# A change to a kernel

A Trainium2 kernel in raw Bass. Each change is traced through the code before it is run; then its result is given, and at the end why.

## The inputs

From the reference program:

~~~python
kernel_name = 'mk_cond_resid_d2_seqx_r2_b44e0b'
_drawn_inputs = setup_inputs
def setup_inputs(seed: int=0):
    np.random.seed(seed)
    _w = jnp.asarray
    def _rec_inputs():
        import jax
        import jax.numpy as jnp
        _rk = jax.random.key(seed)
        x = -0.000125 + 0.9999 * jax.random.normal(jax.random.fold_in(_rk, 1), (8, 512, 2048), jnp.float32)
        _lenS = 512 - jax.random.randint(jax.random.fold_in(_rk, 7), (8,), 0, max(1, 512 // 4) + 1, jnp.int32)
        _lenS2 = 512 - jax.random.randint(jax.random.fold_in(_rk, 8), (8,), 0, max(1, 512 // 4) + 1, jnp.int32)
        itok_B_3_7 = jax.random.randint(jax.random.fold_in(_rk, 11), (8,), 3, 8, jnp.int32)
        itok_B_0_15 = jax.random.randint(jax.random.fold_in(_rk, 12), (8,), 0, 16, jnp.int32)
        return (x, itok_B_3_7, itok_B_0_15)
    x, itok_B_3_7, itok_B_0_15 = _rec_inputs()
    def _L0_cond_setup():
        import jax, jax.numpy as jnp
        import numpy as np
        RANK = 16
        ALPHA = 16.0
        SCALING = ALPHA / RANK
        N_ADAPTERS = 8
        IN_F = 2048
        OUT_F = 2048
        BATCH = 4
        SEQ = 1024
        key = jax.random.key(seed)
        kx, ka, kb, ki = jax.random.split(key, 4)
        x = jax.random.normal(kx, (BATCH, SEQ, IN_F), dtype=jnp.float32)
        A = jax.random.normal(ka, (N_ADAPTERS, OUT_F, RANK), dtype=jnp.float32) * 0.02
        B = jax.random.normal(kb, (N_ADAPTERS, RANK, IN_F), dtype=jnp.float32) * 0.02
        adapter_ids = jax.random.randint(ki, (BATCH,), 0, N_ADAPTERS, dtype=jnp.int32)
        return {'x': x, 'A': A, 'B': B, 'adapter_ids': adapter_ids}
    _L0_cond_all = _L0_cond_setup()
    _L0_cond_in = {k: v for k, v in _L0_cond_all.items() if k in ('A', 'B')}
    del _L0_cond_all
    def _L1_cond_setup():
        import jax, jax.numpy as jnp
        import numpy as np
        SCALING = 16.0 / 16
        key = jax.random.key(seed)
        k1, k2, k3, k4, k5 = jax.random.split(key, 5)
        B, S, D_IN, D_OUT, R, N_ADPT = (8, 1024, 2048, 2048, 16, 16)
        x = jax.random.normal(k1, (B, S, D_IN), dtype=jnp.float32)
        adapter_indices = jax.random.randint(k2, (B,), 0, N_ADPT, dtype=jnp.int32)
        W = jax.random.normal(k3, (D_IN, D_OUT), dtype=jnp.float32) * 0.02
        lora_A = jax.random.normal(k4, (N_ADPT, D_IN, R), dtype=jnp.float32) * 0.02
        lora_B = jax.random.normal(k5, (N_ADPT, R, D_OUT), dtype=jnp.float32) * 0.02
        return {'x': x, 'adapter_indices': adapter_indices, 'W': W, 'lora_A': lora_A, 'lora_B': lora_B}
    _L1_cond_all = _L1_cond_setup()
    _L1_cond_in = {k: v for k, v in _L1_cond_all.items() if k in ('W', 'lora_A', 'lora_B')}
    del _L1_cond_all
    return {'x': x, 'itok_B_3_7': itok_B_3_7, 'itok_B_0_15': itok_B_0_15, 'L0_cond_A': _L0_cond_in['A'], 'L0_cond_B': _L0_cond_in['B'], 'L1_cond_W': _L1_cond_in['W'], 'L1_cond_lora_A': _L1_cond_in['lora_A'], 'L1_cond_lora_B': _L1_cond_in['lora_B']}
def setup_inputs(seed=0):
    import zlib
    import numpy as np
    out = dict(_drawn_inputs(seed))
    spreads = {}
    factors = {}
    for name, (base, spread) in spreads.items():
        noise = np.random.default_rng([zlib.crc32(name.encode()), seed]).standard_normal(out[name].shape)
        drawn = base * np.exp(spread * noise) if base else spread * noise
        out[name] = jnp.asarray(drawn.astype(out[name].dtype))
    for name, factor in factors.items():
        out[name] = (out[name] * factor).astype(out[name].dtype)
    return out
~~~

## The kernel

This version passes the check below.

~~~python
from contextlib import ExitStack
import concourse.bass as bass
from concourse import mybir
F32 = mybir.dt.float32
F32R = mybir.dt.float32r
I32 = mybir.dt.int32
ALU = mybir.AluOpType
P = 128
def lora_residual_program(nc, xT, ids0, ids1, A0, A0n, B0, W, A1, B1, yT):
    NB = ids0.shape[1]
    NA0, R, D = A0.shape
    NA1 = B1.shape[0]
    C = D // P
    N = xT.shape[3]
    HALF = C // 2
    REP = P // R
    BANDS = 4
    BAND = P // BANDS
    X0 = 6 + 2 * C // (N // P)
    LEAD = 9
    with ExitStack() as ctx:
        def sb(name, shape, dt=F32):
            return ctx.enter_context(nc.sbuf_tensor(name, shape, dt))
        def pb(name, shape):
            return ctx.enter_context(nc.psum_tensor(name, shape, F32))
        def sem(name):
            return ctx.enter_context(nc.semaphore(name))
        h_hi = [sb(f"h_hi{i}", [P, C, N], F32R) for i in range(2)]
        h_lo = [sb(f"h_lo{i}", [P, C, N], F32R) for i in range(2)]
        w_raw = [sb(f"w_raw{i}", [P, C + 1, P]) for i in range(2)]
        w_hi = [sb(f"w_hi{i}", [P, C + 1, P], F32R) for i in range(2)]
        w_lo = [sb(f"w_lo{i}", [P, C, P], F32R) for i in range(2)]
        xh = [sb(f"xh{i}", [P, 2, N]) for i in range(2)]
        b_raw = sb("b_raw", [P, C, R])
        a1_raw = sb("a1_raw", [P, C, R])
        a0_raw = sb("a0_raw", [P, C, R])
        lr_stk = [sb(f"lr_stk{i}", [P, 2, 2, 2, 2, R], F32R) for i in range(2)]
        a0_stk = [sb(f"a0_stk{i}", [P, 2, REP, R], F32R) for i in range(2)]
        g_hi = sb("g_hi", [P, 2, 2, 2, R], F32R)
        g_lo = sb("g_lo", [P, 2, 2, 2, R], F32R)
        a_raw = [sb(f"a_raw{i}", [P, 2 * P]) for i in range(2)]
        a_stk = [sb(f"a_stk{i}", [P, 2 * P], F32R) for i in range(2)]
        bx_stk = sb("bx_stk", [P, N], F32R)
        xr_stk = sb("xr_stk", [P, N], F32R)
        y_out = [sb(f"y_out{i}", [P, N]) for i in range(2)]
        ids = sb("ids", [1, 2, NB], I32)
        y_ps = [pb(f"y_ps{i}", [P, N]) for i in range(2)]
        hd_ps = pb("hd_ps", [P, 2, N])
        lr_ps = pb("lr_ps", [P, N])
        g_ps = pb("g_ps", [P, 2 * R])
        ids_loaded = sem("ids_loaded")
        w_loaded = [sem(f"w_loaded{i}") for i in range(2)]
        x0_loaded = [sem(f"x0_loaded{i}") for i in range(X0)]
        x_loaded = [sem(f"x_loaded{i}") for i in range(2)]
        a_loaded = [sem(f"a_loaded{i}") for i in range(2)]
        b_loaded = sem("b_loaded")
        a1_loaded = sem("a1_loaded")
        a0_loaded = sem("a0_loaded")
        y_stored = [sem(f"y_stored{i}") for i in range(2)]
        w_hi_done = sem("w_hi_done")
        w_lo_done = sem("w_lo_done")
        main_done = sem("main_done")
        y_hi_added = sem("y_hi_added")
        y_done = sem("y_done")
        lr_hi_done = sem("lr_hi_done")
        x0_hi_done = sem("x0_hi_done")
        x0_lo_done = sem("x0_lo_done")
        x_hi_done = sem("x_hi_done")
        prep_mm_done = sem("prep_mm_done")
        a_hi_done = sem("a_hi_done")
        a_lo_done = sem("a_lo_done")
        x_joined = sem("x_joined")
        hd_done = sem("hd_done")
        h_added = sem("h_added")
        h_hi_done = sem("h_hi_done")
        lo_done = sem("lo_done")
        g_hi_done = sem("g_hi_done")
        g_lo_done = sem("g_lo_done")
        bx_hi_done = sem("bx_hi_done")
        bx_lo_done = sem("bx_lo_done")
        bx_done = sem("bx_done")
        xr_done = sem("xr_done")
        xr_hi_done = sem("xr_hi_done")
        xr_lo_done = sem("xr_lo_done")
        xr_stacked = sem("xr_stacked")
        lr_zeroed = sem("lr_zeroed")
        x0_raw = [xh[i // 2][:, i % 2, :] for i in range(4)]
        x0_raw += [w_raw[u][:, i:i + N // P, :].rearrange("p c n -> p (c n)")
                   for u in range(2) for i in range(0, C, N // P)]
        x0_raw += [y[:, :] for y in y_out]
        assert len(x0_raw) == X0
        def x0_split_count(c):
            return (lambda done: (done, c // 2 + 1))((x0_lo_done, lo_done)[c % 2])
        block = ctx.enter_context(nc.Block())
        def two(chunk):
            return bass.ds(chunk, 2)
        @block.sync
        def _(sp):
            def load_x0(c):
                if c >= X0:
                    sp.wait_ge(*x0_split_count(c - X0))
                sp.dma_start(x0_raw[c % X0], xT[c // 2, :, c % 2, :]).then_inc(x0_loaded[c % X0], 16)
            sp.dma_start(ids[:, 0, :], ids0).then_inc(ids_loaded, 16)
            sp.dma_start(ids[:, 1, :], ids1).then_inc(ids_loaded, 16)
            for c in range(4):
                load_x0(c)
            sp.wait_ge(ids_loaded, 32)
            def id0(b):
                return sp.value_load(ids[0:1, 0, bass.ds(b, 1)], min_val=0, max_val=NA0 - 1)
            def id1(b):
                return sp.value_load(ids[0:1, 1, bass.ds(b, 1)], min_val=0, max_val=NA1 - 1)
            def rows_rep(dst, src):
                return dst, src.unsqueeze(0).broadcast_to([REP, R, src.shape[-1]])
            def load_w(b, j, u, a1, first=False):
                if not first:
                    sp.wait_ge(w_lo_done, b * C + j - 1)
                sp.dma_start(w_raw[u][:, 0:C, :], W[bass.ds(j, 1), :, :, :].rearrange("a p c n -> (a p) c n")
                             ).then_inc(w_loaded[u], 16)
                dst, src = rows_rep(w_raw[u][:, C, :], B1[bass.ds(a1, 1), :, bass.ds(j * P, P)]
                                    .rearrange("a r n -> (a r) n"))
                sp.dma_start(dst, src).then_inc(w_loaded[u], 16)
            def load_x(bp, j, u):
                sp.wait_ge(lo_done, bp * C + j - 1)
                sp.dma_start(xh[u][:, :, :], xT[bass.ds(bp * HALF + j, 1), :, :, :]
                             .rearrange("a p c n -> (a p) c n")).then_inc(x_loaded[u], 16)
            def load_a(bp, k, u, a0, first=False):
                if not first:
                    sp.wait_ge(a_lo_done, bp * HALF + k - 1)
                dst, src = rows_rep(a_raw[u][:, :], A0[bass.ds(a0, 1), :, bass.ds(k * 2 * P, 2 * P)]
                                    .rearrange("a r n -> (a r) n"))
                sp.dma_start(dst, src).then_inc(a_loaded[u], 16)
            def load_low_rank(bp, a0, a1, first=False):
                if not first:
                    sp.wait_ge(prep_mm_done, bp * HALF)
                for dst, src, a, loaded in ((b_raw, B0, a0, b_loaded), (a1_raw, A1, a1, a1_loaded),
                                            (a0_raw, A0n, a0, a0_loaded)):
                    sp.dma_start(dst[:, :, :], src[bass.ds(a, 1), :, :, :].rearrange("a p c r -> (a p) c r")
                                 ).then_inc(loaded, 16)
            def store_y(s, u):
                sp.wait_ge(y_done, s + 1)
                sp.dma_start(yT[bass.ds(s, 1), :, :].rearrange("a p n -> (a p) n"), y_out[u][:, :]
                             ).then_inc(y_stored[u], 16)
            for u in range(2):
                sp.sem_inc(y_stored[u], 1)
            a0, a1 = id0(0), id1(0)
            load_low_rank(0, a0, a1, first=True)
            for c in range(4, C):
                load_x0(c)
            for u in range(2):
                load_a(0, u, u, a0, first=True)
            for u in range(2):
                sp.wait_ge(*x0_split_count(4 + (u + 1) * C // (N // P) - 1))
                load_w(0, u, u, a1, first=True)
            load_w(0, 2, 0, a1)
            for u in range(2):
                load_a(0, 2 + u, u, a0)
            load_w(0, 3, 1, a1)
            with sp.Fori(2, HALF // 2) as kk:
                for u in range(2):
                    load_a(0, 2 * kk + u, u, a0)
            def batch(b, prep=True, first=False):
                a1_now = id1(b)
                if prep:
                    a0, a1 = id0(b + 1), id1(b + 1)
                    load_low_rank(b + 1, a0, a1)
                def slot(jj, u, kind):
                    j = 2 * jj + u
                    if not (first and isinstance(j, int) and j < 4):
                        load_w(b, j, u, a1_now)
                    if kind == "x":
                        load_x(b + 1, j, u)
                    elif kind == "h":
                        load_a(b + 1, j - HALF, u, a0)
                    if not (first and isinstance(j, int) and j < 3):
                        store_y(b * C + j - 3, 1 - u)
                ahead = 2 if first else 0
                for jj in range(ahead):
                    for u in range(2):
                        slot(jj, u, "x")
                if prep:
                    with sp.Fori(ahead, HALF // 2) as jj:
                        for u in range(2):
                            slot(jj, u, "x")
                    with sp.Fori(HALF // 2, HALF) as jj:
                        for u in range(2):
                            slot(jj, u, "h")
                else:
                    with sp.Fori(0, HALF) as jj:
                        for u in range(2):
                            slot(jj, u, None)
            batch(0, first=True)
            with sp.Fori(1, NB - 1) as b:
                batch(b)
            batch(NB - 1, prep=False)
            for s in range(NB * C - 3, NB * C):
                store_y(s, s % 2)
            for u in range(2):
                sp.wait_ge(y_stored[u], 16 * (NB * C // 2) + 1)
        @block.scalar
        def _(act):
            def split_w(s, u, first=False):
                act.wait_ge(w_loaded[u], (s - u) * 16 + 32)
                if not first:
                    act.wait_ge(main_done, s)
                act.copy(w_hi[u][:, :, :], w_raw[u][:, :, :]).then_inc(w_hi_done, 1)
            def low_rank_split(bp, j, u, first=False):
                if not first:
                    act.wait_ge(prep_mm_done, bp * HALF + j - 1)
                for which, (raw, loaded) in enumerate(((b_raw, b_loaded), (a1_raw, a1_loaded))):
                    act.wait_ge(loaded, bp * 16 + 16)
                    act.copy(lr_stk[u][:, :, which, :, 0, :],
                             raw[:, two(2 * j), :].unsqueeze(2).broadcast_to([P, 2, 2, R]))
                act.wait_ge(a0_loaded, bp * 16 + 16)
                act.copy(a0_stk[u][:, :, :, :],
                         a0_raw[:, two(2 * j), :].unsqueeze(2).broadcast_to([P, 2, REP, R])
                         ).then_inc(lr_hi_done, 1)
            def x0_step(j):
                for c in (2 * j, 2 * j + 1):
                    act.wait_ge(x0_loaded[c % X0], 16 * (c // X0 + 1))
                    act.copy(h_hi[0][:, c, :], x0_raw[c % X0]).then_inc(x0_hi_done, 1)
                low_rank_split(0, j, j % 2, first=(j < 2))
            def x_step(bp, par, j, u):
                low_rank_split(bp, j, u)
                act.wait_ge(x_loaded[u], ((bp - 1) * HALF + j - u) * 8 + 16)
                act.copy(h_hi[par][:, two(2 * j), :], xh[u][:, :, :]).then_inc(x_hi_done, 1)
            def bx_split(bp):
                act.wait_ge(prep_mm_done, (bp + 1) * HALF)
                act.copy(bx_stk[0:P // 2, :], lr_ps[0:P // 2, :]).then_inc(bx_hi_done, 1)
                act.copy(g_hi[:, 1, :, :, :].rearrange("p d s r -> p d (s r)"),
                         g_ps[:, :].unsqueeze(1).broadcast_to([P, 2, 2 * R])).then_inc(g_hi_done, 1)
                act.wait_ge(bx_lo_done, bp + 1)
                act.copy(bx_stk[P // 2:P, :], bx_stk[0:P // 2, :].bitcast(F32)).then_inc(bx_done, 1)
            def a_split(bp, j, u, first=False):
                n = bp * HALF + j - HALF
                act.wait_ge(a_loaded[u], (n - u) * 8 + 16)
                if not first:
                    act.wait_ge(hd_done, n - 1)
                act.copy(a_stk[u][:, :], a_raw[u][:, :]).then_inc(a_hi_done, 1)
            def h_split(bp, par, j, u):
                k = j - HALF
                act.wait_ge(h_added, bp * HALF + k + 1)
                act.copy(h_hi[par][:, two(2 * k), :], xh[u][:, :, :]).then_inc(h_hi_done, 1)
            def xr_split(b):
                act.wait_ge(xr_done, b + 1)
                act.copy(xr_stk[P // 2:P, :], lr_ps[P // 2:P, :]).then_inc(xr_hi_done, 1)
                act.wait_ge(xr_lo_done, b + 1)
                act.copy(xr_stk[0:P // 2, :], xr_stk[P // 2:P, :].bitcast(F32)).then_inc(xr_stacked, 1)
            for j in range(HALF):
                x0_step(j)
            a_split(0, HALF, 0, first=True)
            a_split(0, HALF + 1, 1, first=True)
            split_w(0, 0, first=True)
            bx_split(0)
            split_w(1, 1, first=True)
            h_split(0, 0, HALF, 0)
            a_split(0, HALF + 2, 0)
            h_split(0, 0, HALF + 1, 1)
            xr_split(0)
            with act.Fori(HALF // 2 + 1, HALF - 1) as jj:
                for u in range(2):
                    a_split(0, 2 * jj + u + 1, 1 - u)
                    h_split(0, 0, 2 * jj + u, u)
            a_split(0, C - 1, 1)
            for u in range(2):
                h_split(0, 0, C - 2 + u, u)
            def batch(b, par, prep=True, first=False):
                def x_slot(j, u, w_split=True):
                    if w_split:
                        split_w(b * C + j + 1, 1 - u)
                    x_step(b + 1, 1 - par, j, u)
                if not first:
                    xr_split(b)
                    if prep:
                        act.wait_ge(xr_lo_done, b + 1)
                if not prep:
                    split_w(b * C + 1, 1)
                    with act.Fori(1, HALF) as jj:
                        for u in range(2):
                            split_w(b * C + 2 * jj + u, u)
                    return
                if first:
                    x_slot(0, 0, w_split=False)
                    x_slot(1, 1)
                with act.Fori(1 if first else 0, HALF // 2) as jj:
                    for u in range(2):
                        x_slot(2 * jj + u, u)
                bx_split(b + 1)
                with act.Fori(HALF // 2, HALF) as jj:
                    for u in range(2):
                        j = 2 * jj + u
                        a_split(b + 1, j, u)
                        split_w(b * C + j + 1, 1 - u)
                        h_split(b + 1, 1 - par, j, u)
            batch(0, 0, first=True)
            batch(1, 1)
            with act.Fori(1, NB // 2 - 1) as pair:
                for par in range(2):
                    batch(2 * pair + par, par)
            batch(NB - 2, 0)
            batch(NB - 1, 1, prep=False)
        @block.vector
        def _(dve):
            def split_w(s, u):
                dve.wait_ge(w_hi_done, s + 1)
                dve.tensor_tensor(w_hi[u][P // 2:P, C, :], w_raw[u][P // 2:P, C, :],
                                  w_hi[u][P // 2:P, C, :].bitcast(F32), ALU.subtract)
                dve.tensor_tensor(w_lo[u][:, :, :], w_raw[u][:, 0:C, :],
                                  w_hi[u][:, 0:C, :].bitcast(F32), ALU.subtract).then_inc(w_lo_done, 1)
            def low_rank_split(bp, j, u):
                dve.wait_ge(lr_hi_done, bp * HALF + j + 1)
                for which, raw in enumerate((b_raw, a1_raw)):
                    dve.tensor_tensor(lr_stk[u][:, :, which, :, 1, :],
                                      raw[:, two(2 * j), :].unsqueeze(2).broadcast_to([P, 2, 2, R]),
                                      lr_stk[u][:, :, which, :, 0, :].bitcast(F32), ALU.subtract)
                dve.tensor_tensor(a0_stk[u][:, :, REP // 2:REP, :],
                                  a0_raw[:, two(2 * j), :].unsqueeze(2).broadcast_to([P, 2, REP // 2, R]),
                                  a0_stk[u][:, :, REP // 2:REP, :].bitcast(F32), ALU.subtract)
            def x0_step(j):
                for c in (2 * j, 2 * j + 1):
                    dve.wait_ge(x0_hi_done, c + 1)
                    dve.tensor_tensor(h_lo[0][:, c, :], x0_raw[c % X0], h_hi[0][:, c, :].bitcast(F32),
                                      ALU.subtract).then_inc(x0_split_count(c)[0], 1)
                    if c == 2 * j:
                        low_rank_split(0, j, j % 2)
            def x_step(bp, par, j, u):
                low_rank_split(bp, j, u)
                dve.wait_ge(x_hi_done, (bp - 1) * HALF + j + 1)
                dve.tensor_tensor(h_lo[par][:, two(2 * j), :], xh[u][:, :, :],
                                  h_hi[par][:, two(2 * j), :].bitcast(F32), ALU.subtract).then_inc(lo_done, 1)
            def bx_split(bp):
                dve.wait_ge(bx_hi_done, bp + 1)
                dve.tensor_tensor(bx_stk[BAND:2 * BAND, :], lr_ps[BAND:2 * BAND, :],
                                  bx_stk[BAND:2 * BAND, :].bitcast(F32), ALU.subtract).then_inc(bx_lo_done, 1)
                dve.wait_ge(g_hi_done, bp + 1)
                dve.tensor_tensor(g_lo[:, 1, :, :, :].rearrange("p d s r -> p d (s r)"),
                                  g_ps[:, :].unsqueeze(1).broadcast_to([P, 2, 2 * R]),
                                  g_hi[:, 1, :, :, :].rearrange("p d s r -> p d (s r)").bitcast(F32),
                                  ALU.subtract).then_inc(g_lo_done, 1)
                dve.wait_ge(g_lo_done, bp + 1)
                dve.memset(g_ps[:, :], 0.0)
            def join_x(bp, par, j, u):
                k = j - HALF
                dve.wait_ge(lo_done, bp * C + HALF)
                dve.wait_ge(lo_done, bp * C + j - 1)
                dve.tensor_tensor(xh[u][:, :, :], h_hi[par][:, two(2 * k), :].bitcast(F32),
                                  h_lo[par][:, two(2 * k), :].bitcast(F32), ALU.add).then_inc(x_joined, 1)
            def a_split(bp, j, u):
                dve.wait_ge(a_hi_done, bp * HALF + j - HALF + 1)
                dve.tensor_tensor(a_stk[u][P // 2:P, :], a_raw[u][P // 2:P, :],
                                  a_stk[u][P // 2:P, :].bitcast(F32), ALU.subtract).then_inc(a_lo_done, 1)
            def add_delta(bp, j, u):
                n = bp * HALF + j - HALF
                dve.wait_ge(x_joined, n + 1)
                dve.wait_ge(hd_done, n + 1)
                dve.tensor_tensor(xh[u][:, :, :], hd_ps[:, :, :], xh[u][:, :, :], ALU.add).then_inc(h_added, 1)
            def h_split(bp, par, j, u):
                k = j - HALF
                n = bp * HALF + k
                dve.wait_ge(h_hi_done, n + 1)
                dve.tensor_tensor(h_lo[par][:, two(2 * k), :], xh[u][:, :, :],
                                  h_hi[par][:, two(2 * k), :].bitcast(F32), ALU.subtract).then_inc(lo_done, 1)
            def xr_split(b):
                dve.wait_ge(xr_hi_done, b + 1)
                dve.tensor_tensor(xr_stk[3 * BAND:P, :], lr_ps[3 * BAND:P, :],
                                  xr_stk[3 * BAND:P, :].bitcast(F32), ALU.subtract).then_inc(xr_lo_done, 1)
                dve.wait_ge(xr_lo_done, b + 1)
                dve.memset(lr_ps[:, :], 0.0).then_inc(lr_zeroed, 1)
            def finish_y(b, par, j, u):
                s = b * C + j
                dve.wait_ge(main_done, s + 2)
                dve.wait_ge(y_stored[u], (s - u) * 8 + 1)
                one = bass.ds(j, 1)
                dve.tensor_tensor(y_out[u][:, :], y_ps[u][:, :],
                                  h_hi[par][:, one, :].rearrange("p a n -> p (a n)").bitcast(F32),
                                  ALU.add).then_inc(y_hi_added, 1)
                dve.wait_ge(y_hi_added, s + 1)
                dve.tensor_tensor(y_out[u][:, :], y_out[u][:, :],
                                  h_lo[par][:, one, :].rearrange("p a n -> p (a n)").bitcast(F32),
                                  ALU.add).then_inc(y_done, 1)
            dve.memset(g_ps[:, :], 0.0)
            dve.memset(lr_ps[:, :], 0.0).then_inc(lr_zeroed, 1)
            dve.memset(g_hi[:, 0, :, :, :].bitcast(F32), 0.0)
            dve.memset(g_lo[:, 0, :, :, :].bitcast(F32), 0.0)
            def h0_step(j, u, ahead=True):
                add_delta(0, j, u)
                if ahead:
                    a_split(0, j + 1, 1 - u)
                    join_x(0, 0, j + 1, 1 - u)
                h_split(0, 0, j, u)
            for j in range(HALF):
                x0_step(j)
            a_split(0, HALF, 0)
            join_x(0, 0, HALF, 0)
            bx_split(0)
            split_w(0, 0)
            h0_step(HALF, 0)
            split_w(1, 1)
            h0_step(HALF + 1, 1)
            xr_split(0)
            with dve.Fori(HALF // 2 + 1, HALF - 1) as jj:
                for u in range(2):
                    h0_step(2 * jj + u, u)
            h0_step(C - 2, 0)
            h0_step(C - 1, 1, ahead=False)
            def batch(b, par, prep=True, first=False):
                def x_slot(j, u, w_split=True):
                    if w_split:
                        split_w(b * C + j + 1, 1 - u)
                    x_step(b + 1, 1 - par, j, u)
                    finish_y(b, par, j, u)
                if not first:
                    xr_split(b)
                if not prep:
                    with dve.Fori(0, HALF - 1) as jj:
                        for u in range(2):
                            j = 2 * jj + u
                            split_w(b * C + j + 1, 1 - u)
                            finish_y(b, par, j, u)
                    split_w(b * C + C - 1, 1)
                    for j in range(C - 2, C):
                        finish_y(b, par, j, j % 2)
                    return
                if first:
                    x_slot(0, 0, w_split=False)
                    x_slot(1, 1)
                with dve.Fori(1 if first else 0, HALF // 2) as jj:
                    for u in range(2):
                        x_slot(2 * jj + u, u)
                bx_split(b + 1)
                with dve.Fori(HALF // 2, HALF) as jj:
                    for u in range(2):
                        j = 2 * jj + u
                        a_split(b + 1, j, u)
                        join_x(b + 1, 1 - par, j, u)
                        split_w(b * C + j + 1, 1 - u)
                        add_delta(b + 1, j, u)
                        h_split(b + 1, 1 - par, j, u)
                        finish_y(b, par, j, u)
            batch(0, 0, first=True)
            batch(1, 1)
            with dve.Fori(1, NB // 2 - 1) as pair:
                for par in range(2):
                    batch(2 * pair + par, par)
            batch(NB - 2, 0)
            batch(NB - 1, 1, prep=False)
        @block.tensor
        def _(pe):
            def low_rank_in(bp, par, j, u):
                pe.wait_ge(lr_zeroed, bp + 1)
                pe.wait_ge(lo_done, bp * C + j + 1)
                for c in range(2):
                    cols = lr_stk[u][:, c, :, :, :, :].rearrange("p w d s r -> p (w d s r)")
                    for x in (h_hi[par], h_lo[par]):
                        pe.matmul(lr_ps[:, :], cols,
                                  x[:, bass.ds(2 * j + c, 1), :].rearrange("p a n -> p (a n)"),
                                  start=False, stop=False, skip_group_check=True)
                for c in range(2):
                    last = pe.matmul(g_ps[:, :], a0_stk[u][:, c, :, :].rearrange("p a r -> p (a r)"),
                                     lr_stk[u][:, c, 1, 0, :, :].rearrange("p s r -> p (s r)"),
                                     start=False, stop=False, skip_group_check=True)
                last.then_inc(prep_mm_done, 1)
            def low_rank_join(bp):
                pe.wait_ge(bx_done, bp + 1)
                pe.wait_ge(g_lo_done, bp + 1)
                for g in (g_hi, g_lo):
                    last = pe.matmul(lr_ps[:, :], g[:, :, :, :, :].rearrange("p w d s r -> p (w d s r)"),
                                     bx_stk[:, :], start=False, stop=True, skip_group_check=True)
                last.then_inc(xr_done, 1)
            def h_delta(bp, j, u, first=False):
                n = bp * HALF + j - HALF
                pe.wait_ge(bx_done, bp + 1)
                pe.wait_ge(a_lo_done, n + 1)
                if not first:
                    pe.wait_ge(h_added, n)
                for c in range(2):
                    last = pe.matmul(hd_ps[:, c, :], a_stk[u][:, c * P:(c + 1) * P], bx_stk[:, :],
                                     start=True, stop=True)
                last.then_inc(hd_done, 1)
            def main(b, par, j, u, chunks):
                for c in chunks:
                    if c == 0:
                        pe.wait_ge(w_lo_done, b * C + j + 1)
                    for w, h in ((w_hi, h_hi), (w_hi, h_lo), (w_lo, h_hi)):
                        pe.matmul(y_ps[u][:, :], w[u][:, c, :], h[par][:, c, :],
                                  start=(c == 0 and w is w_hi and h is h_hi), stop=False)
            def low_rank_out(b, u):
                pe.wait_ge(xr_stacked, b + 1)
                pe.matmul(y_ps[u][:, :], w_hi[u][:, C, :], xr_stk[:, :], start=False, stop=True
                          ).then_inc(main_done, 1)
            def slot(b, par, j, u):
                pe.wait_ge(lo_done, (b + 1) * C - 1)
                main(b, par, j, u, range(C - 2))
                pe.wait_ge(lo_done, (b + 1) * C)
                main(b, par, j, u, range(C - 2, C))
                low_rank_out(b, u)
            def batch(b, par, prep=True, first=False):
                if not prep:
                    with pe.Fori(0, HALF) as jj:
                        for u in range(2):
                            slot(b, par, 2 * jj + u, u)
                    return
                if first:
                    low_rank_in(b + 1, 1 - par, 0, 0)
                    for j, steps in ((2, (1, 2)), (3, (3,))):
                        slot(b, par, j, j % 2)
                        for j in steps:
                            low_rank_in(b + 1, 1 - par, j, j % 2)
                with pe.Fori(2 if first else 0, HALF // 2) as jj:
                    for u in range(2):
                        slot(b, par, 2 * jj + u, u)
                        low_rank_in(b + 1, 1 - par, 2 * jj + u, u)
                with pe.Fori(HALF // 2, HALF) as jj:
                    for u in range(2):
                        j = 2 * jj + u
                        main(b, par, j, u, range(LEAD))
                        h_delta(b + 1, j, u)
                        main(b, par, j, u, range(LEAD, C))
                        low_rank_out(b, u)
                low_rank_join(b + 1)
            pe.sem_inc(main_done, 1)
            with pe.Fori(0, HALF // 2) as jj:
                for u in range(2):
                    low_rank_in(0, 0, 2 * jj + u, u)
            h_delta(0, HALF, 0, first=True)
            low_rank_join(0)
            for k in range(HALF):
                if k + 1 < HALF:
                    h_delta(0, HALF + k + 1, (k + 1) % 2)
                pe.wait_ge(lo_done, HALF + k + 1)
                for u in range(2):
                    main(0, 0, u, u, (2 * k, 2 * k + 1))
                    if k + 1 == HALF:
                        low_rank_out(0, u)
            batch(0, 0, first=True)
            batch(1, 1)
            with pe.Fori(1, NB // 2 - 1) as pair:
                for par in range(2):
                    batch(2 * pair + par, par)
            batch(NB - 2, 0)
            batch(NB - 1, 1, prep=False)
_INS = ["xT", "ids0", "ids1", "A0", "A0n", "B0", "W", "A1", "B1"]
def kernel(x, itok_B_3_7, itok_B_0_15, L0_cond_A, L0_cond_B, L1_cond_W, L1_cond_lora_A, L1_cond_lora_B):
    import numpy as np
    import concourse.bacc as bacc
    from concourse.bass_utils import run_bass_kernel_spmd
    nb, n, d = x.shape
    c = d // P
    a0, b0, w, a1, b1 = (np.asarray(v) for v in (L0_cond_A, L0_cond_B, L1_cond_W, L1_cond_lora_A,
                                                 L1_cond_lora_B))
    r = a0.shape[2]
    laid = {
        "xT": np.asarray(x).transpose(0, 2, 1).reshape(nb, c // 2, 2, P, n).transpose(0, 1, 3, 2, 4)
                           .reshape(nb * c // 2, P, 2, n),
        "ids0": np.asarray(itok_B_3_7).reshape(1, nb),
        "ids1": np.asarray(itok_B_0_15).reshape(1, nb),
        "A0": a0.transpose(0, 2, 1),
        "A0n": a0.reshape(-1, c, P, r).transpose(0, 2, 1, 3),
        "B0": b0.reshape(-1, r, c, P).transpose(0, 3, 2, 1),
        "W": w.reshape(c, P, c, P).transpose(2, 1, 0, 3),
        "A1": a1.reshape(-1, c, P, r).transpose(0, 2, 1, 3),
        "B1": b1,
    }
    nc = bacc.Bacc("TRN2", target_bir_lowering=False, num_devices=1)
    arrays, args = {}, []
    for name in _INS:
        a = np.ascontiguousarray(laid[name])
        arrays[f"in_{name}"] = a
        args.append(nc.dram_tensor(f"in_{name}", a.shape, mybir.dt.from_np(a.dtype), kind="ExternalInput").ap())
    out = nc.dram_tensor("out_y", (nb * c, P, n), F32, kind="ExternalOutput").ap()
    lora_residual_program(nc, *args, out)
    got = run_bass_kernel_spmd(nc, [arrays], core_ids=[0]).results[0]["out_y"]
    return np.ascontiguousarray(got.reshape(nb, d, n).transpose(0, 2, 1))
~~~

## The check

Each version is built for the chip and then run in the instruction-level simulator with its race detector on. The run must end, and the outputs must be finite and agree with the reference within bounds. A version can fail by a data race, a semaphore race, a deadlock, NaN or inf, wrong values, a read of memory that it has not written, or a refusal by the build. The simulator fills memory that was never written with NaN and refuses most reads of bytes that still belong to an earlier tile. The race detector takes semaphore waits and drains, with what follows from them, as order. Queue order serves between TensorE's matmuls and transposes, except in the row-tile case below; on another engine it does not order a compute instruction's write after an earlier compute instruction's read, whatever the distance. It also counts as data races, when nothing orders them, two engines on one PSUM bank and 32-partition quadrant, reads included; two matmuls from different row tiles of one tiling mode into one bank and quadrant; and two Pool instructions in which different Q7 cores both read or both write the same 16 partitions, the cores being counted from each operand's start partition. A wait on an engine's compute instruction covers its earlier compute instructions. Most reads of SBUF or PSUM bytes last written under another tensor's name are refused, padding included.

## Change 1, to the kernel above

~~~diff
--- before.py
+++ after.py
@@ -45,7 +45,7 @@
         y_out = [sb(f"y_out{i}", [P, N]) for i in range(2)]
         ids = sb("ids", [1, 2, NB], I32)
         y_ps = [pb(f"y_ps{i}", [P, N]) for i in range(2)]
-        hd_ps = pb("hd_ps", [P, 2, N])
+        hd_ps = [pb(f"hd_ps{i}", [P, 2, N]) for i in range(2)]
         lr_ps = pb("lr_ps", [P, N])
         g_ps = pb("g_ps", [P, 2 * R])
         ids_loaded = sem("ids_loaded")
@@ -63,6 +63,7 @@
         y_hi_added = sem("y_hi_added")
         y_done = sem("y_done")
         lr_hi_done = sem("lr_hi_done")
+        lr_lo_done = sem("lr_lo_done")
         x0_hi_done = sem("x0_hi_done")
         x0_lo_done = sem("x0_lo_done")
         x_hi_done = sem("x_hi_done")
@@ -252,15 +253,14 @@
             split_w(0, 0, first=True)
             bx_split(0)
             split_w(1, 1, first=True)
-            h_split(0, 0, HALF, 0)
-            a_split(0, HALF + 2, 0)
-            h_split(0, 0, HALF + 1, 1)
+            for u in range(2):
+                a_split(0, HALF + 2 + u, u)
+                h_split(0, 0, HALF + u, u)
             xr_split(0)
             with act.Fori(HALF // 2 + 1, HALF - 1) as jj:
                 for u in range(2):
-                    a_split(0, 2 * jj + u + 1, 1 - u)
+                    a_split(0, 2 * jj + u + 2, u)
                     h_split(0, 0, 2 * jj + u, u)
-            a_split(0, C - 1, 1)
             for u in range(2):
                 h_split(0, 0, C - 2 + u, u)
             def batch(b, par, prep=True, first=False):
@@ -306,24 +306,12 @@
                                   w_hi[u][P // 2:P, C, :].bitcast(F32), ALU.subtract)
                 dve.tensor_tensor(w_lo[u][:, :, :], w_raw[u][:, 0:C, :],
                                   w_hi[u][:, 0:C, :].bitcast(F32), ALU.subtract).then_inc(w_lo_done, 1)
-            def low_rank_split(bp, j, u):
-                dve.wait_ge(lr_hi_done, bp * HALF + j + 1)
-                for which, raw in enumerate((b_raw, a1_raw)):
-                    dve.tensor_tensor(lr_stk[u][:, :, which, :, 1, :],
-                                      raw[:, two(2 * j), :].unsqueeze(2).broadcast_to([P, 2, 2, R]),
-                                      lr_stk[u][:, :, which, :, 0, :].bitcast(F32), ALU.subtract)
-                dve.tensor_tensor(a0_stk[u][:, :, REP // 2:REP, :],
-                                  a0_raw[:, two(2 * j), :].unsqueeze(2).broadcast_to([P, 2, REP // 2, R]),
-                                  a0_stk[u][:, :, REP // 2:REP, :].bitcast(F32), ALU.subtract)
             def x0_step(j):
                 for c in (2 * j, 2 * j + 1):
                     dve.wait_ge(x0_hi_done, c + 1)
                     dve.tensor_tensor(h_lo[0][:, c, :], x0_raw[c % X0], h_hi[0][:, c, :].bitcast(F32),
                                       ALU.subtract).then_inc(x0_split_count(c)[0], 1)
-                    if c == 2 * j:
-                        low_rank_split(0, j, j % 2)
             def x_step(bp, par, j, u):
-                low_rank_split(bp, j, u)
                 dve.wait_ge(x_hi_done, (bp - 1) * HALF + j + 1)
                 dve.tensor_tensor(h_lo[par][:, two(2 * j), :], xh[u][:, :, :],
                                   h_hi[par][:, two(2 * j), :].bitcast(F32), ALU.subtract).then_inc(lo_done, 1)
@@ -338,12 +326,6 @@
                                   ALU.subtract).then_inc(g_lo_done, 1)
                 dve.wait_ge(g_lo_done, bp + 1)
                 dve.memset(g_ps[:, :], 0.0)
-            def join_x(bp, par, j, u):
-                k = j - HALF
-                dve.wait_ge(lo_done, bp * C + HALF)
-                dve.wait_ge(lo_done, bp * C + j - 1)
-                dve.tensor_tensor(xh[u][:, :, :], h_hi[par][:, two(2 * k), :].bitcast(F32),
-                                  h_lo[par][:, two(2 * k), :].bitcast(F32), ALU.add).then_inc(x_joined, 1)
             def a_split(bp, j, u):
                 dve.wait_ge(a_hi_done, bp * HALF + j - HALF + 1)
                 dve.tensor_tensor(a_stk[u][P // 2:P, :], a_raw[u][P // 2:P, :],
@@ -352,7 +334,7 @@
                 n = bp * HALF + j - HALF
                 dve.wait_ge(x_joined, n + 1)
                 dve.wait_ge(hd_done, n + 1)
-                dve.tensor_tensor(xh[u][:, :, :], hd_ps[:, :, :], xh[u][:, :, :], ALU.add).then_inc(h_added, 1)
+                dve.tensor_tensor(xh[u][:, :, :], hd_ps[u][:, :, :], xh[u][:, :, :], ALU.add).then_inc(h_added, 1)
             def h_split(bp, par, j, u):
                 k = j - HALF
                 n = bp * HALF + k
@@ -381,27 +363,29 @@
             dve.memset(lr_ps[:, :], 0.0).then_inc(lr_zeroed, 1)
             dve.memset(g_hi[:, 0, :, :, :].bitcast(F32), 0.0)
             dve.memset(g_lo[:, 0, :, :, :].bitcast(F32), 0.0)
-            def h0_step(j, u, ahead=True):
-                add_delta(0, j, u)
-                if ahead:
-                    a_split(0, j + 1, 1 - u)
-                    join_x(0, 0, j + 1, 1 - u)
-                h_split(0, 0, j, u)
             for j in range(HALF):
                 x0_step(j)
             a_split(0, HALF, 0)
-            join_x(0, 0, HALF, 0)
+            a_split(0, HALF + 1, 1)
             bx_split(0)
             split_w(0, 0)
-            h0_step(HALF, 0)
+            add_delta(0, HALF, 0)
+            add_delta(0, HALF + 1, 1)
+            a_split(0, HALF + 2, 0)
+            h_split(0, 0, HALF, 0)
             split_w(1, 1)
-            h0_step(HALF + 1, 1)
+            add_delta(0, HALF + 2, 0)
+            a_split(0, HALF + 3, 1)
+            h_split(0, 0, HALF + 1, 1)
             xr_split(0)
             with dve.Fori(HALF // 2 + 1, HALF - 1) as jj:
                 for u in range(2):
-                    h0_step(2 * jj + u, u)
-            h0_step(C - 2, 0)
-            h0_step(C - 1, 1, ahead=False)
+                    add_delta(0, 2 * jj + u + 1, 1 - u)
+                    a_split(0, 2 * jj + u + 2, u)
+                    h_split(0, 0, 2 * jj + u, u)
+            add_delta(0, C - 1, 1)
+            for u in range(2):
+                h_split(0, 0, C - 2 + u, u)
             def batch(b, par, prep=True, first=False):
                 def x_slot(j, u, w_split=True):
                     if w_split:
@@ -431,7 +415,6 @@
                     for u in range(2):
                         j = 2 * jj + u
                         a_split(b + 1, j, u)
-                        join_x(b + 1, 1 - par, j, u)
                         split_w(b * C + j + 1, 1 - u)
                         add_delta(b + 1, j, u)
                         h_split(b + 1, 1 - par, j, u)
@@ -443,10 +426,43 @@
                     batch(2 * pair + par, par)
             batch(NB - 2, 0)
             batch(NB - 1, 1, prep=False)
+        @block.gpsimd
+        def _(pool):
+            def low_rank_split(bp, j, u):
+                pool.wait_ge(lr_hi_done, bp * HALF + j + 1)
+                for which, raw in enumerate((b_raw, a1_raw)):
+                    pool.tensor_tensor(lr_stk[u][:, :, which, :, 1, :],
+                                      raw[:, two(2 * j), :].unsqueeze(2).broadcast_to([P, 2, 2, R]),
+                                      lr_stk[u][:, :, which, :, 0, :].bitcast(F32), ALU.subtract)
+                pool.tensor_tensor(a0_stk[u][:, :, REP // 2:REP, :],
+                                  a0_raw[:, two(2 * j), :].unsqueeze(2).broadcast_to([P, 2, REP // 2, R]),
+                                  a0_stk[u][:, :, REP // 2:REP, :].bitcast(F32), ALU.subtract).then_inc(lr_lo_done, 1)
+            def join_x(bp, par, j, u):
+                k = j - HALF
+                pool.wait_ge(lo_done, bp * C + HALF)
+                pool.wait_ge(lo_done, bp * C + j - 1)
+                pool.tensor_tensor(xh[u][:, :, :], h_hi[par][:, two(2 * k), :].bitcast(F32),
+                                  h_lo[par][:, two(2 * k), :].bitcast(F32), ALU.add).then_inc(x_joined, 1)
+            for j in range(HALF):
+                low_rank_split(0, j, j % 2)
+            for j in range(HALF, C):
+                join_x(0, 0, j, j % 2)
+            def batch(bp, par):
+                with pool.Fori(0, HALF // 2) as jj:
+                    for u in range(2):
+                        low_rank_split(bp, 2 * jj + u, u)
+                with pool.Fori(HALF // 2, HALF) as jj:
+                    for u in range(2):
+                        join_x(bp, par, 2 * jj + u, u)
+            batch(1, 1)
+            with pool.Fori(1, NB // 2) as pair:
+                for par in range(2):
+                    batch(2 * pair + par, par)
         @block.tensor
         def _(pe):
             def low_rank_in(bp, par, j, u):
                 pe.wait_ge(lr_zeroed, bp + 1)
+                pe.wait_ge(lr_lo_done, bp * HALF + j + 1)
                 pe.wait_ge(lo_done, bp * C + j + 1)
                 for c in range(2):
                     cols = lr_stk[u][:, c, :, :, :, :].rearrange("p w d s r -> p (w d s r)")
@@ -471,9 +487,9 @@
                 pe.wait_ge(bx_done, bp + 1)
                 pe.wait_ge(a_lo_done, n + 1)
                 if not first:
-                    pe.wait_ge(h_added, n)
+                    pe.wait_ge(h_added, n - 1)
                 for c in range(2):
-                    last = pe.matmul(hd_ps[:, c, :], a_stk[u][:, c * P:(c + 1) * P], bx_stk[:, :],
+                    last = pe.matmul(hd_ps[u][:, c, :], a_stk[u][:, c * P:(c + 1) * P], bx_stk[:, :],
                                      start=True, stop=True)
                 last.then_inc(hd_done, 1)
             def main(b, par, j, u, chunks):
@@ -525,7 +541,7 @@
             low_rank_join(0)
             for k in range(HALF):
                 if k + 1 < HALF:
-                    h_delta(0, HALF + k + 1, (k + 1) % 2)
+                    h_delta(0, HALF + k + 1, (k + 1) % 2, first=(k == 0))
                 pe.wait_ge(lo_done, HALF + k + 1)
                 for u in range(2):
                     main(0, 0, u, u, (2 * k, 2 * k + 1))
~~~

### Trace

1. The diff, hunk by hunk. Constants: C=16, HALF=8, N=512, NB=8, REP=8, X0=14.
- `hd_ps` becomes two PSUM tensors [P,2,N], indexed by u.
- New semaphore `lr_lo_done`.
- ACT prologue: `a_split` now runs two steps ahead of `h_split`; the separate `a_split(0, C - 1, 1)` goes.
- DVE loses `low_rank_split` and its calls in `x0_step` and `x_step`.
- DVE loses `join_x`.
- DVE `add_delta` reads `hd_ps[u]`.
- DVE prologue: `h0_step` is replaced by an order with `add_delta` one step ahead of `h_split`.
- The DVE batch loop loses the `join_x` call.
- New GpSimd block: `low_rank_split` (lr_stk, a0_stk, increments `lr_lo_done`) and `join_x` (xh, increments `x_joined`).
- PE `low_rank_in` waits on `lr_lo_done`.
- PE `h_delta` waits `h_added >= n - 1` and writes `hd_ps[u]`.
- PE prologue passes `first=(k == 0)`.

2. Does PSUM still fit? `y_ps` 2 × 2048 B = 2 banks; `hd_ps` 2 × 4096 B = 4 banks; `lr_ps` 2048 B; `g_ps` 128 B. Sum 4096+8192+2048+128 = 14464 B of 16384, eight banks when `g_ps` takes its own. It fits. The GpSimd operands (`lr_stk`, `b_raw`, `a1_raw`, `a0_raw`, `a0_stk`, `xh`, `h_hi`, `h_lo`) are all SBUF and all start at partition 0, so the PSUM ban on GpSimd is not touched and each core keeps its own 16 partitions.

3. Does the new prologue order deadlock? Counts for batch 0: x0 steps bring `lo_done` to 8 (odd c only); DVE `h_split(j)` brings it to j+1. Pool `join_x(j)` waits `lo_done >= 8` and `lo_done >= j - 1`: j=8 and 9 need 8, j=10 needs 9, j=11 needs 10, j=15 needs 14.
- DVE `add_delta(8)` needs `x_joined` 1, `hd_done` 1. PE `h_delta(8)` needs `bx_done` 1 and `a_lo_done` 1; ACT runs `a_split` 8, 9, `split_w(0)`, `bx_split(0)`, and DVE's `bx_split(0)` precedes its adds. Met.
- DVE `add_delta(9)` needs `hd_done` 2: PE passes `low_rank_join(0)`, then `h_delta(9)` needs `a_lo_done` 2, given early. Met.
- DVE `a_split(10)` needs `a_hi_done` 3. ACT first runs `split_w(1, 1)`, whose load SP issues before `load_w(0, 2, 0, a1)`. ACT `a_split(10)` needs `a_loaded[0]` 32: SP passes `load_w(0,2)` (`w_lo_done` 1, DVE `split_w(0,0)`), then `load_a(0,2)` needs `a_lo_done` 1. Met.
- DVE `h_split(8)` needs ACT `h_split(8)`, `h_added` 1; `lo_done` becomes 9.
- DVE `add_delta(10)` needs `x_joined` 3 (`lo_done` 9) and `hd_done` 3. PE at k=0 waits `lo_done` 9, does the main chunks, then `h_delta(10)` with `a_lo_done` 3, `h_added` 1. Met.
- Loop jj=5, u=0: `add_delta(11)` needs `lo_done` 10 (given by `h_split(9)`) and `hd_done` 4; `a_split(12)` needs ACT `a_split(12)`, which follows `xr_split(0)` and needs `hd_done` 3 and SP's `load_a(0,4)`, after `load_w(0,3)` with `w_lo_done` 2. Met.
- The last trip jj=6, u=1 does add 14, `a_split(15)`, `h_split(13)`; then add 15 and splits 14, 15. All eight of each kind occur.
Pool batches: 1, then pairs 1..3 give bp 2..7; `lr_lo_done` and `x_joined` both end at 64, which matches PE's last wait 7·8+7+1. No wait cycle appears.

4. Is `hd_ps[u]` reuse ordered? `h_delta` n writes slot n%2, last read by `add_delta` n−2, whose increment makes `h_added` = n−1. `pe.wait_ge(h_added, n - 1)` closes it. n=0 and n=1 write fresh tensors with `start=True`. The two slots lie in different banks, so DVE reading one while PE writes the other does not collide.

5. Is the moved `low_rank_split` ordered? Pool reads ACT's high halves after `lr_hi_done`; PE reads the low halves after the new `lr_lo_done` wait. ACT overwrites `lr_stk[u]` and `a0_stk[u]` after `prep_mm_done >= bp * HALF + j - 1`, which follows PE's step j−2 and so Pool's step j−2. SP reloads the raw tiles after `prep_mm_done >= bp * HALF`, behind the last Pool split of the earlier batch. Each path is a chain of waits.

6. Is `xh[u]` ordered for Pool's join? `join_x(j)` writes `xh[u]` after `lo_done >= bp*C + j - 1`, which is DVE `h_split(j-2)`, itself behind ACT's copy through `h_hi_done`. For j=8, 9 the count `bp*C + 8` covers the last DVE x step and ACT's copies. `add_delta` reads after `x_joined`. ACT's later overwrite of `h_hi` chunks 2k follows `h_added`, hence `x_joined`. SP's `load_x` waits on `lo_done` counts that trail the joins. The buffer is covered on every side.

7. Which waits left DVE with the removed `join_x`? `dve.wait_ge(lo_done, bp * C + HALF)` and `dve.wait_ge(lo_done, bp * C + j - 1)`. DVE `h_split(j)` overwrites `h_lo` chunks read by the join; it waits `h_hi_done`, behind `h_added` and `x_joined`, so that read is ordered. PE's reads of those chunks in `low_rank_in` are covered through `hd_done`. `add_delta` inherits the `lo_done` knowledge through `x_joined`.

8. Which waits left DVE with the removed `low_rank_split`? `dve.wait_ge(lr_hi_done, bp * HALF + j + 1)`. In `x_step` the following `x_hi_done` wait is on a later ACT instruction and covers the same. In `x0_step` the waits on `x0_hi_done` still guard `h_lo[0]`. But that wait also carried PE progress: ACT's `low_rank_split(0, j)` waits `prep_mm_done >= j - 1`, and PE passes `lo_done >= j + 1` before each step.

9. Can `lo_done` waits now be met at different increments? Each semaphore still has one incrementing engine, counting by 1 in order: `lo_done`, `x0_lo_done` on DVE, `x_joined`, `lr_lo_done` on Pool. No wait is ambiguous.

10. Consecutive Pool instructions. The Trainium skill, GPSIMD Engine Reference, states that a core starts the next Pool instruction while others still work on the earlier one, and that the hazard is partitions written by a different core. The three splits write disjoint bytes; joins 8 and 9 write `xh[0]` and `xh[1]`; every operand maps core k to partitions 16k..16k+15. No cross-core pair arises.

11. The initial memsets. `g_hi`/`g_lo` zero halves reach PE through `g_lo_done`, a later DVE instruction. `g_ps` zeroing at the end of `bx_split` precedes `xr_split`'s `lr_zeroed` increment, which `low_rank_in` waits on. Unchanged by the new order.

12. ACT `a_split` two ahead: `a_stk[u]` overwrite waits `hd_done >= n - 1`, the matmul n−2, which followed `a_lo_done`. Closed by that line.

13. Weighing. No race, cycle or count mismatch was found, and the arithmetic is only relocated. The riskiest access is Pool's write of `xh[u]`, closed by `pool.wait_ge(lo_done, bp * C + HALF)` and `pool.wait_ge(lo_done, bp * C + j - 1)`. The residual risk lies at the build: GpSimd writing float32r outputs with broadcast four- and five-dimensional patterns and register offsets inside `Fori`, on which the Trainium skill does not say. The forecast is a pass.

Verdict before the run: it passes the check (chance of passing: 72 in 100).

### Result

The version passed the check.

## Why change 1 passed

A near version failed with a data race:

~~~text
RaceCondition: Serialization hazard (Pool instruction with Q7 core 4 reading SBUF partitions 64-79 then Pool instruction with Q7 core 0 reading SBUF partitions 64-79): the earlier instruction is Pool instruction #29 and engine Pool is only synchronized with Pool instructions through #23 when the current instruction issues; two Q7 cores both reading, or both writing, the same 16 SBUF partitions at the same time can corrupt data and hang the Pool engine (seen on trn2 hardware). Make the Pool engine wait for the earlier instruction's completion before it issues the current one.
Earlier instruction:
[cut]
~~~

From that version to this one (the hunks that bear on the fault; 5 others are left out):

~~~diff
--- before.py
+++ after.py
@@ -328,4 +327,8 @@
                 dve.wait_ge(g_lo_done, bp + 1)
                 dve.memset(g_ps[:, :], 0.0)
+            def a_split(bp, j, u):
+                dve.wait_ge(a_hi_done, bp * HALF + j - HALF + 1)
+                dve.tensor_tensor(a_stk[u][P // 2:P, :], a_raw[u][P // 2:P, :],
+                                  a_stk[u][P // 2:P, :].bitcast(F32), ALU.subtract).then_inc(a_lo_done, 1)
             def add_delta(bp, j, u):
                 n = bp * HALF + j - HALF
@@ -442,5 +447,4 @@
                 low_rank_split(0, j, j % 2)
             for j in range(HALF, C):
-                a_split(0, j, j % 2)
                 join_x(0, 0, j, j % 2)
             def batch(bp, par):
@@ -450,5 +454,4 @@
                 with pool.Fori(HALF // 2, HALF) as jj:
                     for u in range(2):
-                        a_split(bp, 2 * jj + u, u)
                         join_x(bp, par, 2 * jj + u, u)
             batch(1, 1)
~~~

The exposed place is the new GpSimd block. The deciding rule comes from the check and the message: two Pool instructions conflict when different Q7 cores both read, or both write, the same 16 partitions and nothing orders them, cores being counted from each operand's start partition.

The near version also ran `a_split` on Pool, with `a_stk[u][P // 2:P, :]` and `a_raw[u][P // 2:P, :]`. These start at partition 64, so core 0 reads 64-79. `low_rank_split` and `join_x` start at partition 0, where core 4 reads 64-79. That matches the message. The pair is likely the last `low_rank_split` subtract and the first `a_split(0, j, j % 2)`, whose only wait is `a_hi_done`; ACT gives it with `first=True`, ordered behind Pool only through step 5 by its earlier `prep_mm_done` wait. Steps 6 and 7 hold six subtracts, which matches the gap from #23 to #29.

Here `a_split` stays on DVE, as in the passing kernel, where no Q7 cores are involved. Every remaining Pool operand spans partitions 0-127, so each core keeps the same 16 partitions. The Pool results reach their readers through `pe.wait_ge(lr_lo_done, bp * HALF + j + 1)` and `dve.wait_ge(x_joined, n + 1)`. `pe.wait_ge(h_added, n - 1)` orders reuse of `hd_ps[u]`.

The hazard is real on trn2. This version on a chip: not run.

The trace in hindsight. Steps 2 and 10 decided it: all Pool operands start at partition 0. Step 10 cited only the write-then-read form; the message shows read against read counts too.

Step 13 is false in one detail: it speaks of five-dimensional patterns, but every Pool operand has at most four dimensions, as in `lr_stk[u][:, :, which, :, 1, :]`.

Step 8 raised the lost `lr_hi_done` wait without closing it; the run shows no race there. The build doubt of step 13, float32r outputs and broadcast patterns on GpSimd, is settled for the build and simulator only.

To carry over. When elementwise work moves to GpSimd, list the start partition of every Pool operand. Two Pool instructions that both read, or both write, the same 16 partitions from different start partitions need a completion wait or an explicit drain between them, even when neither writes.
